# A change to a kernel

A Trainium2 kernel in Tile for eight cores. Each change is traced through the code before it is run; then its result is given, and at the end why.

## The inputs

From the reference program:

~~~python
kernel_name = 'mk_seq_preln_d1_jaxref_r2_58f5d5'
~~~

The reference program's inputs, by name, type and shape, before any split over the cores:

~~~text
L0_attn_hidden_states: bfloat16 [4, 1024, 1024]
L0_attn_Wq: bfloat16 [1024, 1024]
L0_attn_bq: bfloat16 [1024]
L0_attn_Wk: bfloat16 [1024, 1024]
L0_attn_bk: bfloat16 [1024]
L0_attn_Wv: bfloat16 [1024, 1024]
L0_attn_bv: bfloat16 [1024]
L0_ffn_weight: bfloat16 [1024, 1024]
L0_ffn_scale_weight: bfloat16 [1024]
L0_ffn_bias: bfloat16 [1024]
~~~

## The kernel

This version passes the check below.

~~~python
import concourse.bass as bass
from concourse import mybir
from concourse.masks import make_identity
from concourse.kernels.custom_comms.mesh import (
    tile_mesh_allgather_device,
    tile_mesh_alltoall_device,
)
F32 = mybir.dt.float32
BF = mybir.dt.bfloat16
ALU = mybir.AluOpType
ACT = mybir.ActivationFunctionType
AX = mybir.AxisListType
GROUP = [list(range(8))]
HEADS = ("core_b", "hbm")
def input_shard_spec():
    return {
        "L0_attn_hidden_states": ("core_a", None, None),
        "L0_attn_Wq": (None, HEADS),
        "L0_attn_Wk": (None, HEADS),
        "L0_attn_Wv": (None, HEADS),
        "L0_attn_bq": (HEADS,),
        "L0_attn_bk": (HEADS,),
        "L0_attn_bv": (HEADS,),
    }
def kernel(tc, ins, outs):
    nc = tc.nc
    x = ins["L0_attn_hidden_states"]
    out = outs[0]
    P = 128
    with (
        tc.sbuf_pool(name="const", bufs=1) as cp,
        tc.sbuf_pool(name="work", bufs=1) as wp,
        tc.sbuf_pool(name="stream", bufs=3) as sp,
        tc.psum_pool(name="psum", bufs=2) as pp,
    ):
        def ps(tag, shape, dt, bufs):
            return pp.tile(shape, dt, name=tag, tag=tag, bufs=bufs)
        ident = cp.tile([P, P], BF, name="ident")
        make_identity(nc, ident[:])
        blk1 = cp.tile([P, 2, 2, 8], BF, name="blk1")
        nc.vector.memset(blk1[:], 0.0)
        for p in range(2):
            for m in range(2):
                for s in range(2):
                    c = 4 * p + 2 * m + s
                    nc.vector.memset(blk1[64 * s : 64 * s + 64, p, m, c : c + 1], 1.0)
        iota1 = cp.tile([P, 64], BF, name="iota1")
        nc.gpsimd.iota(iota1[:], pattern=[[1, 64]], base=1, channel_multiplier=0,
                       allow_small_or_imprecise_dtypes=True)
        mhalf = cp.tile([P, 8], F32, name="mhalf")
        nc.vector.memset(mhalf[:], -0.5)
        W = {}
        for k in "qkv":
            W[k] = cp.tile([P, 8, 256], BF, name="w" + k)
        def load_w(k):
            nc.scalar.dma_start(out=W[k][:], in_=ins["L0_attn_W" + k].rearrange("(a p) c -> p a c", p=P))
        def load_x(p, t):
            xx = sp.tile([P, 1024], BF, name="xt", tag="xt", bufs=4)
            nc.sync.dma_start(out=xx[:], in_=x[p, t * P : (t + 1) * P, :])
            return xx
        xt0 = [load_x(0, t) for t in range(4)]
        load_w("q")
        brow = cp.tile([P, 2, 2], BF, name="brow")
        with nc.allow_non_contiguous_dma(reason="small bias columns"):
            nc.scalar.dma_start(out=brow[:, 0, :], in_=ins["L0_attn_bq"].rearrange("(m p) -> p m", p=P))
            nc.scalar.dma_start(out=brow[:, 1, :], in_=ins["L0_attn_bk"].rearrange("(m p) -> p m", p=P))
        bcol = cp.tile([P, 2, 2], F32, name="bcol")
        nc.vector.tensor_copy(bcol[:], brow[:])
        load_w("k")
        load_w("v")
        pid = nc.sync.partition_id()
        col0 = (pid % 4) * 256
        bvb = cp.tile([P, 256], BF, name="bvb")
        fbb = cp.tile([P, 1024], BF, name="fbb")
        scl_b = cp.tile([P, 8], BF, name="scl_b")
        scl = cp.tile([P, 8], F32, name="scl")
        def layer_norm(src, dst):
            st = sp.tile([P, 2, 6], F32, name="st")
            for c in range(2):
                nc.vector.bn_stats(st[:, c, :], src[:, c * 512 : (c + 1) * 512])
            mv = sp.tile([P, 2], F32, name="mv")
            nc.vector.bn_aggr(mv[:], st[:])
            rs2 = sp.tile([P, 1], F32, name="rs2")
            nc.vector.tensor_scalar(mv[:, 1:2], mv[:, 1:2], 1e-5, None, op0=ALU.add)
            nc.gpsimd.tensor_tensor(rs2[:], mv[:, 1:2], mhalf[:, 0:1], op=ALU.pow)
            nc.vector.tensor_scalar(dst, src, mv[:, 0:1], rs2[:, 0:1], op0=ALU.subtract, op1=ALU.mult)
        def transpose8(src, dst3, eng):
            tp = ps("tp", [P, 8, P], BF, 2)
            for a in range(8):
                nc.tensor.transpose(tp[:, a, :], src[:, a * P : (a + 1) * P], ident[:])
            if eng == 0:
                nc.vector.tensor_copy(dst3, tp[:])
            else:
                nc.scalar.copy(dst3, tp[:])
        pts = [cp.tile([P, 8, 256], BF, name=f"pt{i}") for i in range(2)]
        for t in pts:
            nc.gpsimd.memset(t[64:128, 0, 0:128], 0.0)
            nc.gpsimd.memset(t[0:64, 0, 128:256], 0.0)
        QA = cp.tile([65, 4, 1024], BF, name="QA")
        KA = cp.tile([65, 4, 1024], BF, name="KA")
        nc.gpsimd.memset(KA[64:65, :, :], 1.0)
        VAs = [cp.tile([P, 8, 4, 65], BF, name=f"VA{i}") for i in range(2)]
        for t in VAs:
            nc.gpsimd.memset(t[:, :, :, 64:65], 1.0)
        gblk = [cp.tile([P, P], BF, name=f"gblk{i}") for i in range(2)]
        for t in gblk:
            nc.gpsimd.memset(t[:], 0.0)
        def vkeys(j):
            return slice(j * P - 64, j * P + 64)
        def big(name):
            return sp.tile([P, 8, 1024], BF, name=name, tag="big", bufs=2)
        xnT = [None, None]
        QT = [wp.tile([P, 2, 1024], BF, name=f"QT{i}") for i in range(2)]
        KT = [wp.tile([P, 2, 1024], BF, name=f"KT{i}") for i in range(2)]
        ul = [wp.tile([P, 8, 256], BF, name=f"ul{i}") for i in range(2)]
        q2s = [None, None]
        nmx = [wp.tile([P, 4, 8], BF, name=f"nmx{i}") for i in range(2)]
        def ln_x(p):
            xnT[p] = big(f"xnT{p}")
            for t in range(8):
                xx = xt0[t] if p == 0 and t < 4 else load_x(p, t)
                xn = sp.tile([P, 1024], BF, name="xn", tag="xn", bufs=2)
                layer_norm(xx[:], xn[:])
                transpose8(xn[:], xnT[p][:, :, t * P : (t + 1) * P], 1)
        def proj(p, k, bi, dst):
            for n in range(2):
                for m in range(2):
                    acc = ps("mm", [P, 512], F32, 2)
                    for a in range(8):
                        nc.tensor.matmul(acc[:], W[k][:, a, m * P : (m + 1) * P],
                                         xnT[p][:, a, n * 512 : (n + 1) * 512], start=a == 0, stop=a == 7)
                    d = slice(n * 512, (n + 1) * 512)
                    nc.scalar.activation(dst[:, m, d], acc[:], ACT.Identity, bias=bcol[:, bi, m : m + 1])
                    if k == "q":
                        nc.scalar.activation(q2s[p][:, m, d], acc[:], ACT.Square, bias=bcol[:, bi, m : m + 1])
        def do_q(p):
            q2s[p] = sp.tile([P, 2, 1024], BF, name="q2", tag="t4", bufs=3)
            proj(p, "q", 0, QT[p])
        def qa(p):
            for s in range(2):
                nc.sync.dma_start(out=QA[0:64, s::2, :], in_=QT[p][64 * s : 64 * s + 64, :, :])
        def do_k(p):
            proj(p, "k", 1, KT[p])
        def ka(p):
            for s in range(2):
                nc.sync.dma_start(out=KA[0:64, s::2, :], in_=KT[p][64 * s : 64 * s + 64, :, :])
        def do_v(p):
            for j in range(8):
                acc = ps("mm", [P, 512], F32, 2)
                for a in range(8):
                    if j == 0:
                        for s in range(2):
                            nc.tensor.matmul(acc[64 * s : 64 * s + 64, 0:256], xnT[p][:, a, 960 * s : 960 * s + 64],
                                             W["v"][:, a, :], start=a == 0, stop=a == 7)
                    else:
                        nc.tensor.matmul(acc[:, 0:256], xnT[p][:, a, vkeys(j)], W["v"][:, a, :],
                                         start=a == 0, stop=a == 7)
                nc.scalar.copy(VAs[p][:, j, :, 0:64], acc[:, 0:256].rearrange("p (h d) -> p h d", d=64))
        def pass1(p):
            for m in range(2):
                for i in range(4):
                    accs = [ps("sc", [P, 512], F32, 3) for _ in range(2)]
                    for bb in range(2):
                        b = 2 * i + bb
                        for s in range(2):
                            q = QT[p][64 * s : 64 * s + 64, m, b * P : (b + 1) * P]
                            o = accs[s][:, bb * 256 : (bb + 1) * 256]
                            kk = KT[p][64 * s : 64 * s + 64, m, :]
                            if b == 0:
                                nc.tensor.matmul(o[:, 64:256], q, kk[:, 0:192], start=True, stop=True)
                                nc.tensor.matmul(o[:, 0:64], q, kk[:, 0:64], start=True, stop=True)
                            elif b == 7:
                                nc.tensor.matmul(o[:, 0:192], q, kk[:, 832:1024], start=True, stop=True)
                                nc.tensor.matmul(o[:, 192:256], q, kk[:, 960:1024], start=True, stop=True)
                            else:
                                nc.tensor.matmul(o, q, kk[:, b * P - 64 : b * P + 192], start=True, stop=True)
                    for s in range(2):
                        nc.vector.tensor_reduce(nmx[p][:, 2 * m + s, 2 * i : 2 * i + 2],
                                                accs[s][:].rearrange("p (b k) -> p b k", k=256),
                                                axis=AX.X, op=ALU.max, negate=True)
        def maxrow(p):
            for m in range(2):
                tpm = ps("tp", [P, 8, P], BF, 2)
                nc.tensor.transpose(tpm[0:16, 0, :], nmx[p][:, 2 * m : 2 * m + 2, :].rearrange("p h b -> p (h b)"),
                                    ident[:])
                nmT = sp.tile([16, P], BF, name="nmT", bufs=2)
                nc.vector.tensor_copy(nmT[:], tpm[0:16, 0, :])
                nc.sync.dma_start(out=QA[64:65, 2 * m : 2 * m + 2, :].rearrange("o h (b q) -> o (h b) q", q=P),
                                  in_=nmT[:])
        def pass2(p):
            VA = VAs[p]
            for h in range(4):
                pt = pts[h % 2]
                for i in range(4):
                    acc = ps("sc", [P, 512], F32, 3)
                    for jj in range(2):
                        j = 2 * i + jj
                        o = acc[:, jj * 256 : (jj + 1) * 256]
                        if j == 0:
                            for s in range(2):
                                nc.tensor.matmul(o[64 * s : 64 * s + 64, s * P : (s + 1) * P],
                                                 KA[:, h, 960 * s : 960 * s + 64], QA[:, h, 896 * s : 896 * s + P],
                                                 start=True, stop=True)
                        else:
                            nc.tensor.matmul(o, KA[:, h, vkeys(j)], QA[:, h, (j - 1) * P : (j + 1) * P],
                                             start=True, stop=True)
                    if i == 0:
                        nc.scalar.activation(pt[0:64, 0, 0:128], acc[0:64, 0:128], ACT.Exp, scale=0.125)
                        nc.scalar.activation(pt[64:128, 0, 128:256], acc[64:128, 128:256], ACT.Exp, scale=0.125)
                        nc.scalar.activation(pt[:, 1, :], acc[:, 256:512], ACT.Exp, scale=0.125)
                    else:
                        nc.scalar.activation(pt[:, 2 * i : 2 * i + 2, :].rearrange("p a k -> p (a k)"), acc[:],
                                             ACT.Exp, scale=0.125)
                for i in range(2):
                    pv = ps("pv", [P, 4, 65], F32, 1)
                    for bb in range(4):
                        b = 4 * i + bb
                        nc.tensor.matmul(pv[:, bb, :], pt[:, b, (0 if b == 0 else 128) : (128 if b == 0 else 256)],
                                         VA[:, b, h, :], start=True, stop=False)
                        j = (b + 1) % 8
                        hs = 128 if b == 7 else 0
                        nc.tensor.matmul(pv[:, bb, :], pt[:, j, hs : hs + 128], VA[:, j, h, :], start=False, stop=True)
                    rv = sp.tile([P, 4, 1], F32, name="rv")
                    nc.vector.reciprocal(rv[:], pv[:, :, 64:65])
                    nc.vector.tensor_tensor(ul[p][:, 4 * i : 4 * i + 4, h * 64 : h * 64 + 64], pv[:, :, 0:64],
                                            rv[:].to_broadcast([P, 4, 64]), op=ALU.mult)
        def norms():
            n2 = wp.tile([8, 1024], F32, name="n2")
            for n in range(2):
                acc = ps("mm", [P, 512], F32, 2)
                for p in range(2):
                    for m in range(2):
                        nc.tensor.matmul(acc[0:8, :], blk1[:, p, m, :], q2s[p][:, m, n * 512 : (n + 1) * 512],
                                         start=p == 0 and m == 0, stop=p == 1 and m == 1)
                nc.scalar.copy(n2[:, n * 512 : (n + 1) * 512], acc[0:8, :])
            return n2
        def topk(n2):
            m8 = wp.tile([8, 64], F32, name="m8")
            nw = [sp.tile([8, 1024], F32, name="nw", tag="t4", bufs=3) for i in range(2)]
            src = n2
            for r in range(8):
                nc.vector.max(m8[:, r * 8 : r * 8 + 8], src[:])
                if r < 7:
                    nc.vector.match_replace(nw[r % 2][:], m8[:, r * 8 : r * 8 + 8], src[:], -1.0)
                    src = nw[r % 2]
            mask = nw[0]
            nc.vector.tensor_scalar(mask[:], n2[:], m8[:, 61:62], None, op0=ALU.is_ge)
            nc.vector.memset(mask[:, 0:1], 1.0)
            nc.vector.memset(mask[:, 1023:1024], 1.0)
            rank = nw[1]
            nc.vector.tensor_tensor_scan(rank[:], mask[:], mask[:], 0.0, op0=ALU.add, op1=ALU.max)
            nc.vector.scalar_tensor_tensor(mask[:], rank[:], 64.0, mask[:], op0=ALU.is_le, op1=ALU.mult)
            rk = wp.tile([8, 1024], BF, name="rk")
            nc.vector.tensor_tensor(rk[:], rank[:], mask[:], op=ALU.mult)
            tpr = ps("tp", [P, 8, P], BF, 2)
            for b in range(8):
                nc.tensor.transpose(tpr[:, b, 0:8], rk[:, b * P : (b + 1) * P], ident[0:8, 0:8])
            rkT = wp.tile([P, 2, 8, 4, 1], BF, name="rkT")
            nc.vector.tensor_copy(rkT[:, :, :, :, 0], tpr[:, :, 0:8].rearrange("p b (u h) -> p u b h", h=4))
            nmk = wp.tile([P, 2, 8, 4, 1], BF, name="nmk")
            nc.vector.tensor_scalar(nmk[:], rkT[:], 0.0, None, op0=ALU.is_equal)
            return rkT, nmk
        def onehot(p):
            S = wp.tile([P, 8, 4, 64], BF, name=f"S{p}")
            for b in range(8):
                nc.vector.tensor_tensor(S[:, b], rkT[:, p, b].to_broadcast([P, 4, 64]),
                                        iota1[:].unsqueeze(1).to_broadcast([P, 4, 64]), op=ALU.is_equal)
            return S
        def global_a(p, S):
            gout = []
            for m in range(2):
                tpq = ps("tp", [P, 8, P], BF, 2)
                for b in range(8):
                    nc.tensor.transpose(tpq[:, b, :], QT[p][:, m, b * P : (b + 1) * P], ident[:])
                Qk = sp.tile([P, 8, P], BF, name="Qk", bufs=1)
                nc.scalar.copy(Qk[:], tpq[:])
                tps = ps("tp", [P, 8, P], BF, 2)
                for b in range(8):
                    nc.tensor.transpose(tps[:, b, :], S[:, b, 2 * m : 2 * m + 2, :].rearrange("p h g -> p (h g)"),
                                        ident[:])
                ST = sp.tile([P, 8, P], BF, name="ST", bufs=4)
                nc.scalar.copy(ST[:], tps[:])
                qg = ps("mm", [P, 512], F32, 2)
                for b in range(8):
                    nc.tensor.matmul(qg[:, 0:128], Qk[:, b, :],
                                     S[:, b, 2 * m : 2 * m + 2, :].rearrange("p h g -> p (h g)"),
                                     start=b == 0, stop=b == 7)
                QgT = sp.tile([P, 64], BF, name="QgT", bufs=2)
                for s in range(2):
                    nc.scalar.copy(QgT[64 * s : 64 * s + 64, :], qg[64 * s : 64 * s + 64, 64 * s : 64 * s + 64])
                gm = sp.tile([P, 2], F32, name="gm", bufs=2)
                accs = []
                for n in range(2):
                    acc = ps("sc", [P, 512], F32, 3)
                    accs.append(acc)
                    for s in range(2):
                        hp = slice(64 * s, 64 * s + 64)
                        nc.tensor.matmul(acc[hp, :], QgT[hp, :], KT[p][hp, m, n * 512 : (n + 1) * 512],
                                         start=True, stop=True)
                    nc.vector.tensor_reduce(gm[:, n : n + 1], acc[:], axis=AX.X, op=ALU.max)
                gb = sp.tile([P, 1], F32, name="gb", bufs=2)
                nc.vector.tensor_tensor(gb[:], gm[:, 0:1], gm[:, 1:2], op=ALU.max)
                gn = sp.tile([P, 1], F32, name="gn", bufs=2)
                nc.vector.tensor_scalar(gn[:], gb[:], -0.125, None, op0=ALU.mult)
                Pg = sp.tile([P, 1024], BF, name="Pg", bufs=2)
                gs = sp.tile([P, 2], F32, name="gs", bufs=2)
                for n in range(2):
                    nc.scalar.activation(Pg[:, n * 512 : (n + 1) * 512], accs[n][:], ACT.Exp, bias=gn[:, 0:1],
                                         scale=0.125, accum_out=gs[:, n : n + 1])
                gt = sp.tile([P, 1], F32, name="gt", bufs=2)
                nc.vector.tensor_tensor(gt[:], gs[:, 0:1], gs[:, 1:2], op=ALU.add)
                gr = sp.tile([P, 1], F32, name="gr", bufs=2)
                nc.vector.reciprocal(gr[:], gt[:])
                tpg = ps("tp", [P, 8, P], BF, 2)
                for j in range(8):
                    if j == 0:
                        for s in range(2):
                            nc.tensor.transpose(tpg[64 * s : 64 * s + 64, 0, :], Pg[:, 960 * s : 960 * s + 64], ident[:])
                    else:
                        nc.tensor.transpose(tpg[:, j, :], Pg[:, vkeys(j)], ident[:])
                PgT = sp.tile([P, 8, P], BF, name="PgT", bufs=1)
                nc.vector.tensor_copy(PgT[:], tpg[:])
                gc = ps("mm", [P, 512], F32, 2)
                for j in range(8):
                    nc.tensor.matmul(gc[:, 0:128].rearrange("p (h d) -> p h d", d=64), PgT[:, j, :],
                                     VAs[p][:, j, 2 * m : 2 * m + 2, 0:64], start=j == 0, stop=j == 7)
                gb2 = gblk2[p][m]
                for s in range(2):
                    hp = slice(64 * s, 64 * s + 64)
                    nc.vector.tensor_scalar(gb2[hp, hp], gc[hp, hp], gr[hp, :], None, op0=ALU.mult)
                gout.append((ST, gb2))
            return gout
        gblk2 = [gblk, [cp.tile([P, P], BF, name=f"gblkb{i}") for i in range(2)]]
        for t in gblk2[1]:
            nc.gpsimd.memset(t[:], 0.0)
        def load_xs(p):
            xs = wp.tile([P, 8, 256], BF, name=f"xs{p}")
            nc.sync.dma_start(out=xs[:], in_=x[p].rearrange("(b t) c -> t b c", t=P)[:, :, bass.ds(col0, 256)])
            return xs
        def addb(xs):
            nc.gpsimd.tensor_tensor(xs[:], xs[:], bvb[:].unsqueeze(1).to_broadcast([P, 8, 256]), op=ALU.add)
        def combine(p, xsb, gout):
            ux = ul[p][:].rearrange("p b (h d) -> p b h d", d=64)
            snd = sp.tile([P, 8, 256], BF, name="snd", tag="snd", bufs=1)
            for i in range(2):
                for b in range(4 * i, 4 * i + 4):
                    nc.gpsimd.tensor_tensor(ux[:, b], ux[:, b], nmk[:, p, b].to_broadcast([P, 4, 64]), op=ALU.mult)
                bs = slice(4 * i, 4 * i + 4)
                nc.gpsimd.tensor_tensor(ul[p][:, bs, :], ul[p][:, bs, :], xsb[:, bs, :], op=ALU.add)
                for m in range(2):
                    ST, gb2 = gout[m]
                    sc = ps("mm", [P, 512], F32, 2)
                    for bb in range(4):
                        nc.tensor.matmul(sc[:, bb * P : (bb + 1) * P], ST[:, 4 * i + bb, :], gb2[:],
                                         start=True, stop=True)
                    nc.vector.tensor_tensor(snd[:, bs, m * P : (m + 1) * P],
                                            sc[:].rearrange("p (b f) -> p b f", f=P),
                                            ul[p][:, bs, m * P : (m + 1) * P], op=ALU.add)
            rcv = sp.tile([P, 8, 256], BF, name="rcv", tag="rcv", bufs=1)
            tile_mesh_alltoall_device(tc, rcv[:], snd[:], replica_groups=GROUP)
            return rcv
        def prep_w():
            wT = big("wT")
            for o in range(8):
                wn = sp.tile([P, 1024], BF, name="wn", tag="wn", bufs=2)
                nc.scalar.dma_start(out=wn[:], in_=ins["L0_ffn_weight"][o * P : (o + 1) * P, :])
                nc.gpsimd.tensor_scalar(wn[:], wn[:], scl[:, o : o + 1], 0.0, op0=ALU.mult, op1=ALU.add)
                transpose8(wn[:], wT[:, :, o * P : (o + 1) * P], 1)
            return wT
        def ffn(p, rcv):
            for j in range(2):
                x1 = rcv[:, 4 * j : 4 * j + 4, :].rearrange("p r f -> p (r f)")
                xn2 = sp.tile([P, 1024], BF, name="xn2", bufs=1)
                layer_norm(x1, xn2[:])
                x2T = sp.tile([P, 8, P], BF, name="x2T", bufs=2)
                transpose8(xn2[:], x2T[:], 1)
                x1b = sp.tile([P, 1024], F32, name="x1b", tag="t4", bufs=3)
                nc.gpsimd.tensor_tensor(x1b[:], x1, fbb[:], op=ALU.add)
                ob = sp.tile([P, 1024], BF, name="ob", bufs=2)
                for hf in range(2):
                    acc = ps("mm", [P, 512], F32, 2)
                    hs = slice(hf * 512, (hf + 1) * 512)
                    for a in range(8):
                        nc.tensor.matmul(acc[:], x2T[:, a, :], wT[:, a, hs], start=a == 0, stop=a == 7)
                    nc.vector.tensor_tensor(ob[:, hs], acc[:], x1b[:, hs], op=ALU.add)
                every = big("every")
                tile_mesh_allgather_device(tc, every[:], ob[:], "R P F -> S P R F", replica_groups=GROUP)
                nc.sync.dma_start(out=out[2 * j + p].rearrange("(r t) c -> t r c", t=P), in_=every[:])
        with tc.manual_schedule(engines={mybir.EngineType.Pool, mybir.EngineType.SP}):
            ln_x(0)
            do_q(0)
            qa(0)
            do_k(0)
            ka(0)
            do_v(0)
            with nc.allow_non_contiguous_dma(reason="scale columns"):
                nc.scalar.dma_start(out=scl_b[:], in_=ins["L0_ffn_scale_weight"].rearrange("(a p) -> p a", p=P))
            nc.scalar.dma_start(out=bvb[:], in_=ins["L0_attn_bv"][:].partition_broadcast(P))
            nc.scalar.dma_start(out=fbb[:], in_=ins["L0_ffn_bias"][:].partition_broadcast(P))
            ln_x(1)
            do_q(1)
            n2 = norms()
            pass1(0)
            maxrow(0)
            rkT, nmk = topk(n2)
            do_k(1)
            do_v(1)
            nc.vector.tensor_copy(scl[:], scl_b[:])
            xs = [load_xs(p) for p in range(2)]
            for p in range(2):
                addb(xs[p])
            pass2(0)
            wT = prep_w()
            qa(1)
            ka(1)
            S0 = onehot(0)
            g0 = global_a(0, S0)
            rcv0 = combine(0, xs[0], g0)
            pass1(1)
            maxrow(1)
            S1 = onehot(1)
            g1 = global_a(1, S1)
            ffn(0, rcv0)
            pass2(1)
            rcv1 = combine(1, xs[1], g1)
            ffn(1, rcv1)
~~~

## The check

Each version is built for the chip and then run in the instruction-level simulator with its race detector on. The run must end, and the outputs must be finite and agree with the reference within bounds. A version can fail by a data race, a semaphore race, a deadlock, NaN or inf, wrong values, a read of memory that it has not written, or a refusal by the build. The simulator fills memory that was never written with NaN and refuses most reads of bytes that still belong to an earlier tile. Tile gives a tile its slot at its first write; tiles of one tag take their slots in the order in which the code first writes them, while other ready work may be reordered; a deadlock over slots is found when the kernel is built. The race detector takes semaphore waits and drains, with what follows from them, as order. Queue order serves between TensorE's matmuls and transposes, except in the row-tile case below; on another engine it does not order a compute instruction's write after an earlier compute instruction's read, whatever the distance. It also counts as data races, when nothing orders them, two engines on one PSUM bank and 32-partition quadrant, reads included; two matmuls from different row tiles of one tiling mode into one bank and quadrant; and two Pool instructions in which different Q7 cores both read or both write the same 16 partitions, the cores being counted from each operand's start partition. A wait on an engine's compute instruction covers its earlier compute instructions. Most reads of SBUF or PSUM bytes last written under another tensor's name are refused, padding included.

## Change 1, to the kernel above

~~~diff
--- before.py
+++ after.py
@@ -32,18 +32,25 @@
         tc.sbuf_pool(name="work", bufs=1) as wp,
         tc.sbuf_pool(name="stream", bufs=3) as sp,
         tc.psum_pool(name="psum", bufs=2) as pp,
+        tc.tile_pool(name="dram", bufs=1, space=bass.MemoryType.DRAM) as dp,
     ):
         def ps(tag, shape, dt, bufs):
             return pp.tile(shape, dt, name=tag, tag=tag, bufs=bufs)
         ident = cp.tile([P, P], BF, name="ident")
         make_identity(nc, ident[:])
-        blk1 = cp.tile([P, 2, 2, 8], BF, name="blk1")
-        nc.vector.memset(blk1[:], 0.0)
-        for p in range(2):
-            for m in range(2):
-                for s in range(2):
-                    c = 4 * p + 2 * m + s
-                    nc.vector.memset(blk1[64 * s : 64 * s + 64, p, m, c : c + 1], 1.0)
+        strip = cp.tile([P, 64], BF, name="strip")
+        nc.vector.memset(strip[:], 0.0)
+        for s in range(2):
+            nc.vector.memset(strip[64 * s : 64 * s + 64, 31 + s : 32 + s], 1.0)
+        pfx = cp.tile([32, 32], BF, name="pfx")
+        nc.vector.memset(pfx[:], 0.0)
+        for c in (8, 16, 24):
+            nc.vector.tensor_tensor(pfx[:, c:32], pfx[:, c:32], ident[0:32, 0 : 32 - c], op=ALU.add)
+        forced = cp.tile([32, 256], F32, name="forced")
+        nc.vector.memset(forced[:], 0.0)
+        nc.vector.memset(forced[:, 255:256], 1.0)
+        nc.vector.memset(forced[0:24, 255:256], 0.0)
+        nc.vector.memset(forced[0:8, 0:1], 1.0)
         iota1 = cp.tile([P, 64], BF, name="iota1")
         nc.gpsimd.iota(iota1[:], pattern=[[1, 64]], base=1, channel_multiplier=0,
                        allow_small_or_imprecise_dtypes=True)
@@ -122,8 +129,9 @@
                 xn = sp.tile([P, 1024], BF, name="xn", tag="xn", bufs=2)
                 layer_norm(xx[:], xn[:])
                 transpose8(xn[:], xnT[p][:, :, t * P : (t + 1) * P], 1)
-        def proj(p, k, bi, dst):
-            for n in range(2):
+                yield
+        def proj(p, k, bi, dst, halves=(0, 1)):
+            for n in halves:
                 for m in range(2):
                     acc = ps("mm", [P, 512], F32, 2)
                     for a in range(8):
@@ -133,14 +141,16 @@
                     nc.scalar.activation(dst[:, m, d], acc[:], ACT.Identity, bias=bcol[:, bi, m : m + 1])
                     if k == "q":
                         nc.scalar.activation(q2s[p][:, m, d], acc[:], ACT.Square, bias=bcol[:, bi, m : m + 1])
-        def do_q(p):
+                    yield
+        def alloc_q2(p):
             q2s[p] = sp.tile([P, 2, 1024], BF, name="q2", tag="t4", bufs=3)
-            proj(p, "q", 0, QT[p])
+        def do_q(p, halves=(0, 1)):
+            return proj(p, "q", 0, QT[p], halves)
         def qa(p):
             for s in range(2):
                 nc.sync.dma_start(out=QA[0:64, s::2, :], in_=QT[p][64 * s : 64 * s + 64, :, :])
         def do_k(p):
-            proj(p, "k", 1, KT[p])
+            return proj(p, "k", 1, KT[p])
         def ka(p):
             for s in range(2):
                 nc.sync.dma_start(out=KA[0:64, s::2, :], in_=KT[p][64 * s : 64 * s + 64, :, :])
@@ -156,10 +166,11 @@
                         nc.tensor.matmul(acc[:, 0:256], xnT[p][:, a, vkeys(j)], W["v"][:, a, :],
                                          start=a == 0, stop=a == 7)
                 nc.scalar.copy(VAs[p][:, j, :, 0:64], acc[:, 0:256].rearrange("p (h d) -> p h d", d=64))
+                yield
         def pass1(p):
             for m in range(2):
                 for i in range(4):
-                    accs = [ps("sc", [P, 512], F32, 3) for _ in range(2)]
+                    accs = [ps("sc", [P, 512], F32, 2), ps("gs", [P, 512], F32, 2)]
                     for bb in range(2):
                         b = 2 * i + bb
                         for s in range(2):
@@ -178,21 +189,26 @@
                         nc.vector.tensor_reduce(nmx[p][:, 2 * m + s, 2 * i : 2 * i + 2],
                                                 accs[s][:].rearrange("p (b k) -> p b k", k=256),
                                                 axis=AX.X, op=ALU.max, negate=True)
-        def maxrow(p):
+                    yield
+                maxrow(p, m)
+        def maxrow(p, m):
+            tpm = ps("tp", [P, 8, P], BF, 2)
+            nc.tensor.transpose(tpm[0:16, 0, :], nmx[p][:, 2 * m : 2 * m + 2, :].rearrange("p h b -> p (h b)"),
+                                ident[:])
+            nmT = sp.tile([16, P], BF, name="nmT", bufs=4)
+            nc.vector.tensor_copy(nmT[:], tpm[0:16, 0, :])
+            nmTs[p, m] = nmT
+        nmTs = {}
+        def put_max(p):
             for m in range(2):
-                tpm = ps("tp", [P, 8, P], BF, 2)
-                nc.tensor.transpose(tpm[0:16, 0, :], nmx[p][:, 2 * m : 2 * m + 2, :].rearrange("p h b -> p (h b)"),
-                                    ident[:])
-                nmT = sp.tile([16, P], BF, name="nmT", bufs=2)
-                nc.vector.tensor_copy(nmT[:], tpm[0:16, 0, :])
                 nc.sync.dma_start(out=QA[64:65, 2 * m : 2 * m + 2, :].rearrange("o h (b q) -> o (h b) q", q=P),
-                                  in_=nmT[:])
+                                  in_=nmTs[p, m][:])
         def pass2(p):
             VA = VAs[p]
             for h in range(4):
                 pt = pts[h % 2]
                 for i in range(4):
-                    acc = ps("sc", [P, 512], F32, 3)
+                    acc = ps("sc", [P, 512], F32, 2)
                     for jj in range(2):
                         j = 2 * i + jj
                         o = acc[:, jj * 256 : (jj + 1) * 256]
@@ -211,8 +227,11 @@
                     else:
                         nc.scalar.activation(pt[:, 2 * i : 2 * i + 2, :].rearrange("p a k -> p (a k)"), acc[:],
                                              ACT.Exp, scale=0.125)
+                    if i % 2:
+                        yield
                 for i in range(2):
-                    pv = ps("pv", [P, 4, 65], F32, 1)
+                    pvb = ps("mm", [P, 512], F32, 2)
+                    pv = pvb[:, 0:260].rearrange("p (b d) -> p b d", d=65)
                     for bb in range(4):
                         b = 4 * i + bb
                         nc.tensor.matmul(pv[:, bb, :], pt[:, b, (0 if b == 0 else 128) : (128 if b == 0 else 256)],
@@ -222,133 +241,165 @@
                         nc.tensor.matmul(pv[:, bb, :], pt[:, j, hs : hs + 128], VA[:, j, h, :], start=False, stop=True)
                     rv = sp.tile([P, 4, 1], F32, name="rv")
                     nc.vector.reciprocal(rv[:], pv[:, :, 64:65])
+                    nc.vector.tensor_tensor(rv[:], rv[:], nmk[:, p, 4 * i : 4 * i + 4, h], op=ALU.mult)
                     nc.vector.tensor_tensor(ul[p][:, 4 * i : 4 * i + 4, h * 64 : h * 64 + 64], pv[:, :, 0:64],
                                             rv[:].to_broadcast([P, 4, 64]), op=ALU.mult)
+                    yield
+                if h % 2:
+                    hs = slice((h // 2) * P, (h // 2 + 1) * P)
+                    nc.gpsimd.tensor_tensor(ul[p][:, :, hs], ul[p][:, :, hs], xs[p][:, :, hs], op=ALU.add)
         def norms():
-            n2 = wp.tile([8, 1024], F32, name="n2")
-            for n in range(2):
-                acc = ps("mm", [P, 512], F32, 2)
-                for p in range(2):
-                    for m in range(2):
-                        nc.tensor.matmul(acc[0:8, :], blk1[:, p, m, :], q2s[p][:, m, n * 512 : (n + 1) * 512],
-                                         start=p == 0 and m == 0, stop=p == 1 and m == 1)
-                nc.scalar.copy(n2[:, n * 512 : (n + 1) * 512], acc[0:8, :])
+            n2 = wp.tile([32, 256], F32, name="n2")
+            acc = ps("mm", [P, 512], F32, 2)
+            k = 0
+            for p in range(2):
+                for m in range(2):
+                    for c in range(4):
+                        o = 8 * c + 4 * p + 2 * m
+                        nc.tensor.matmul(acc[0:32, 0:256], strip[:, 31 - o : 63 - o],
+                                         q2s[p][:, m, c * 256 : (c + 1) * 256], start=k == 0, stop=k == 15)
+                        k += 1
+            nc.scalar.copy(n2[:], acc[0:32, 0:256])
             return n2
+        cdram = dp.tile([32, 64], F32, name="cdram")
+        rkT = wp.tile([P, 2, 8, 4, 1], BF, name="rkT")
+        nmk = wp.tile([P, 2, 8, 4, 1], F32, name="nmk")
         def topk(n2):
-            m8 = wp.tile([8, 64], F32, name="m8")
-            nw = [sp.tile([8, 1024], F32, name="nw", tag="t4", bufs=3) for i in range(2)]
-            src = n2
-            for r in range(8):
-                nc.vector.max(m8[:, r * 8 : r * 8 + 8], src[:])
-                if r < 7:
-                    nc.vector.match_replace(nw[r % 2][:], m8[:, r * 8 : r * 8 + 8], src[:], -1.0)
-                    src = nw[r % 2]
+            nw = [wp.tile([32, 256], F32, name=f"nw{i}") for i in range(2)]
+            def rounds(src, dst):
+                for r in range(8):
+                    nc.vector.max(dst[:, r * 8 : r * 8 + 8], src[:])
+                    if r < 7:
+                        nc.vector.match_replace(nw[r % 2][:], dst[:, r * 8 : r * 8 + 8], src[:], -1.0)
+                        src = nw[r % 2]
+                    yield
+            c64 = wp.tile([32, 64], F32, name="c64")
+            yield from rounds(n2, c64)
+            nc.sync.dma_start(out=cdram[:], in_=c64[:])
+            cand = wp.tile([32, 256], F32, name="cand")
+            for c in range(4):
+                (nc.sync if c % 2 else nc.scalar).dma_start(
+                    out=cand[8 * c : 8 * c + 8, :].rearrange("r (c k) -> r c k", k=64),
+                    in_=cdram[:].rearrange("(c r) k -> r c k", r=8))
+            for _ in range(9):
+                yield
+            m8 = wp.tile([32, 64], F32, name="m8")
+            yield from rounds(cand, m8)
             mask = nw[0]
-            nc.vector.tensor_scalar(mask[:], n2[:], m8[:, 61:62], None, op0=ALU.is_ge)
-            nc.vector.memset(mask[:, 0:1], 1.0)
-            nc.vector.memset(mask[:, 1023:1024], 1.0)
+            nc.vector.scalar_tensor_tensor(mask[:], n2[:], m8[:, 61:62], forced[:], op0=ALU.is_ge, op1=ALU.max)
             rank = nw[1]
             nc.vector.tensor_tensor_scan(rank[:], mask[:], mask[:], 0.0, op0=ALU.add, op1=ALU.max)
-            nc.vector.scalar_tensor_tensor(mask[:], rank[:], 64.0, mask[:], op0=ALU.is_le, op1=ALU.mult)
-            rk = wp.tile([8, 1024], BF, name="rk")
-            nc.vector.tensor_tensor(rk[:], rank[:], mask[:], op=ALU.mult)
+            cnt = wp.tile([32, 1], BF, name="cnt")
+            nc.vector.tensor_copy(cnt[:], rank[:, 255:256])
+            acc = ps("mm", [P, 512], F32, 2)
+            nc.tensor.matmul(acc[0:32, 0:1], pfx[:], cnt[:], start=True, stop=True)
+            off = wp.tile([32, 1], F32, name="off")
+            nc.vector.tensor_copy(off[:], acc[0:32, 0:1])
+            nc.vector.scalar_tensor_tensor(rank[:], rank[:], off[:, 0:1], mask[:], op0=ALU.add, op1=ALU.mult)
+            rk = wp.tile([32, 256], BF, name="rk")
+            nc.vector.scalar_tensor_tensor(rk[:], rank[:], 64.0, rank[:], op0=ALU.is_le, op1=ALU.mult)
             tpr = ps("tp", [P, 8, P], BF, 2)
+            for f in range(2):
+                nc.tensor.transpose(tpr[:, f, 0:32], rk[:, f * P : (f + 1) * P], ident[0:32, 0:32])
+            for p in range(2):
+                nc.vector.tensor_copy(rkT[:, p, :, :, 0].rearrange("q (c f) h -> q f c h", f=2),
+                                      tpr[:, 0:2, 0:32].rearrange("q f (c u h) -> q u f c h", u=2, h=4)[:, p])
+            nc.vector.tensor_scalar(nmk[:], rkT[:], 0.0, None, op0=ALU.is_equal)
+            yield
+        Ss = [wp.tile([P, 8, 4, 64], BF, name=f"S{p}") for p in range(2)]
+        def onehot(p):
             for b in range(8):
-                nc.tensor.transpose(tpr[:, b, 0:8], rk[:, b * P : (b + 1) * P], ident[0:8, 0:8])
-            rkT = wp.tile([P, 2, 8, 4, 1], BF, name="rkT")
-            nc.vector.tensor_copy(rkT[:, :, :, :, 0], tpr[:, :, 0:8].rearrange("p b (u h) -> p u b h", h=4))
-            nmk = wp.tile([P, 2, 8, 4, 1], BF, name="nmk")
-            nc.vector.tensor_scalar(nmk[:], rkT[:], 0.0, None, op0=ALU.is_equal)
-            return rkT, nmk
-        def onehot(p):
-            S = wp.tile([P, 8, 4, 64], BF, name=f"S{p}")
+                nc.vector.tensor_tensor(Ss[p][:, b], rkT[:, p, b].to_broadcast([P, 4, 64]),
+                                        iota1[:].unsqueeze(1).to_broadcast([P, 4, 64]), op=ALU.is_equal)
+        STs = {}
+        def qtok(p, m):
+            tpq = ps("tp", [P, 8, P], BF, 2)
             for b in range(8):
-                nc.vector.tensor_tensor(S[:, b], rkT[:, p, b].to_broadcast([P, 4, 64]),
-                                        iota1[:].unsqueeze(1).to_broadcast([P, 4, 64]), op=ALU.is_equal)
-            return S
-        def global_a(p, S):
-            gout = []
-            for m in range(2):
-                tpq = ps("tp", [P, 8, P], BF, 2)
-                for b in range(8):
-                    nc.tensor.transpose(tpq[:, b, :], QT[p][:, m, b * P : (b + 1) * P], ident[:])
-                Qk = sp.tile([P, 8, P], BF, name="Qk", bufs=1)
-                nc.scalar.copy(Qk[:], tpq[:])
-                tps = ps("tp", [P, 8, P], BF, 2)
-                for b in range(8):
-                    nc.tensor.transpose(tps[:, b, :], S[:, b, 2 * m : 2 * m + 2, :].rearrange("p h g -> p (h g)"),
-                                        ident[:])
-                ST = sp.tile([P, 8, P], BF, name="ST", bufs=4)
-                nc.scalar.copy(ST[:], tps[:])
-                qg = ps("mm", [P, 512], F32, 2)
-                for b in range(8):
-                    nc.tensor.matmul(qg[:, 0:128], Qk[:, b, :],
-                                     S[:, b, 2 * m : 2 * m + 2, :].rearrange("p h g -> p (h g)"),
-                                     start=b == 0, stop=b == 7)
-                QgT = sp.tile([P, 64], BF, name="QgT", bufs=2)
-                for s in range(2):
-                    nc.scalar.copy(QgT[64 * s : 64 * s + 64, :], qg[64 * s : 64 * s + 64, 64 * s : 64 * s + 64])
-                gm = sp.tile([P, 2], F32, name="gm", bufs=2)
-                accs = []
-                for n in range(2):
-                    acc = ps("sc", [P, 512], F32, 3)
-                    accs.append(acc)
-                    for s in range(2):
-                        hp = slice(64 * s, 64 * s + 64)
-                        nc.tensor.matmul(acc[hp, :], QgT[hp, :], KT[p][hp, m, n * 512 : (n + 1) * 512],
-                                         start=True, stop=True)
-                    nc.vector.tensor_reduce(gm[:, n : n + 1], acc[:], axis=AX.X, op=ALU.max)
-                gb = sp.tile([P, 1], F32, name="gb", bufs=2)
-                nc.vector.tensor_tensor(gb[:], gm[:, 0:1], gm[:, 1:2], op=ALU.max)
-                gn = sp.tile([P, 1], F32, name="gn", bufs=2)
-                nc.vector.tensor_scalar(gn[:], gb[:], -0.125, None, op0=ALU.mult)
-                Pg = sp.tile([P, 1024], BF, name="Pg", bufs=2)
-                gs = sp.tile([P, 2], F32, name="gs", bufs=2)
-                for n in range(2):
-                    nc.scalar.activation(Pg[:, n * 512 : (n + 1) * 512], accs[n][:], ACT.Exp, bias=gn[:, 0:1],
-                                         scale=0.125, accum_out=gs[:, n : n + 1])
-                gt = sp.tile([P, 1], F32, name="gt", bufs=2)
-                nc.vector.tensor_tensor(gt[:], gs[:, 0:1], gs[:, 1:2], op=ALU.add)
-                gr = sp.tile([P, 1], F32, name="gr", bufs=2)
-                nc.vector.reciprocal(gr[:], gt[:])
-                tpg = ps("tp", [P, 8, P], BF, 2)
-                for j in range(8):
-                    if j == 0:
-                        for s in range(2):
-                            nc.tensor.transpose(tpg[64 * s : 64 * s + 64, 0, :], Pg[:, 960 * s : 960 * s + 64], ident[:])
-                    else:
-                        nc.tensor.transpose(tpg[:, j, :], Pg[:, vkeys(j)], ident[:])
-                PgT = sp.tile([P, 8, P], BF, name="PgT", bufs=1)
-                nc.vector.tensor_copy(PgT[:], tpg[:])
-                gc = ps("mm", [P, 512], F32, 2)
-                for j in range(8):
-                    nc.tensor.matmul(gc[:, 0:128].rearrange("p (h d) -> p h d", d=64), PgT[:, j, :],
-                                     VAs[p][:, j, 2 * m : 2 * m + 2, 0:64], start=j == 0, stop=j == 7)
-                gb2 = gblk2[p][m]
+                nc.tensor.transpose(tpq[:, b, :], QT[p][:, m, b * P : (b + 1) * P], ident[:])
+            Qk = sp.tile([P, 8, P], BF, name="Qk", bufs=2)
+            nc.scalar.copy(Qk[:], tpq[:])
+            return Qk
+        def global_a(p, m):
+            S = Ss[p]
+            Qk = qtok(p, m)
+            yield
+            qg = ps("mm", [P, 512], F32, 2)
+            for b in range(8):
+                nc.tensor.matmul(qg[:, 0:128], Qk[:, b, :],
+                                 S[:, b, 2 * m : 2 * m + 2, :].rearrange("p h g -> p (h g)"),
+                                 start=b == 0, stop=b == 7)
+            QgT = sp.tile([P, 64], BF, name="QgT", bufs=2)
+            for s in range(2):
+                nc.vector.tensor_copy(QgT[64 * s : 64 * s + 64, :], qg[64 * s : 64 * s + 64, 64 * s : 64 * s + 64])
+            yield
+            gm = sp.tile([P, 2], F32, name="gm", bufs=2)
+            accs = []
+            for n in range(2):
+                acc = ps("gs", [P, 512], F32, 2)
+                accs.append(acc)
                 for s in range(2):
                     hp = slice(64 * s, 64 * s + 64)
-                    nc.vector.tensor_scalar(gb2[hp, hp], gc[hp, hp], gr[hp, :], None, op0=ALU.mult)
-                gout.append((ST, gb2))
-            return gout
+                    nc.tensor.matmul(acc[hp, :], QgT[hp, :], KT[p][hp, m, n * 512 : (n + 1) * 512],
+                                     start=True, stop=True)
+                nc.vector.tensor_reduce(gm[:, n : n + 1], acc[:], axis=AX.X, op=ALU.max)
+            gn = sp.tile([P, 1], F32, name="gn", bufs=2)
+            nc.vector.tensor_scalar(gn[:], gm[:, 0:1], gm[:, 1:2], -0.125, op0=ALU.max, op1=ALU.mult)
+            yield
+            tps = ps("tp", [P, 8, P], BF, 2)
+            for b in range(8):
+                nc.tensor.transpose(tps[:, b, :], S[:, b, 2 * m : 2 * m + 2, :].rearrange("p h g -> p (h g)"),
+                                    ident[:])
+            ST = sp.tile([P, 8, P], BF, name="ST", bufs=4)
+            nc.scalar.copy(ST[:], tps[:])
+            yield
+            Pg = sp.tile([P, 1024], BF, name="Pg", bufs=2)
+            gs = sp.tile([P, 2], F32, name="gs", bufs=2)
+            for n in range(2):
+                nc.scalar.activation(Pg[:, n * 512 : (n + 1) * 512], accs[n][:], ACT.Exp, bias=gn[:, 0:1],
+                                     scale=0.125, accum_out=gs[:, n : n + 1])
+            gt = sp.tile([P, 1], F32, name="gt", bufs=2)
+            nc.vector.tensor_tensor(gt[:], gs[:, 0:1], gs[:, 1:2], op=ALU.add)
+            gr = sp.tile([P, 1], F32, name="gr", bufs=2)
+            nc.vector.reciprocal(gr[:], gt[:])
+            yield
+            tpg = ps("tp", [P, 8, P], BF, 2)
+            for j in range(8):
+                if j == 0:
+                    for s in range(2):
+                        nc.tensor.transpose(tpg[64 * s : 64 * s + 64, 0, :], Pg[:, 960 * s : 960 * s + 64], ident[:])
+                else:
+                    nc.tensor.transpose(tpg[:, j, :], Pg[:, vkeys(j)], ident[:])
+            PgT = sp.tile([P, 8, P], BF, name="PgT", bufs=2)
+            nc.vector.tensor_copy(PgT[:], tpg[:])
+            yield
+            gc = ps("mm", [P, 512], F32, 2)
+            for j in range(8):
+                nc.tensor.matmul(gc[:, 0:128].rearrange("p (h d) -> p h d", d=64), PgT[:, j, :],
+                                 VAs[p][:, j, 2 * m : 2 * m + 2, 0:64], start=j == 0, stop=j == 7)
+            gb2 = gblk2[p][m]
+            for s in range(2):
+                hp = slice(64 * s, 64 * s + 64)
+                nc.vector.tensor_scalar(gb2[hp, hp], gc[hp, hp], gr[hp, :], None, op0=ALU.mult)
+            STs[p, m] = (ST, gb2)
+            yield
         gblk2 = [gblk, [cp.tile([P, P], BF, name=f"gblkb{i}") for i in range(2)]]
         for t in gblk2[1]:
             nc.gpsimd.memset(t[:], 0.0)
+        xs = [wp.tile([P, 8, 256], BF, name=f"xs{p}") for p in range(2)]
         def load_xs(p):
-            xs = wp.tile([P, 8, 256], BF, name=f"xs{p}")
-            nc.sync.dma_start(out=xs[:], in_=x[p].rearrange("(b t) c -> t b c", t=P)[:, :, bass.ds(col0, 256)])
-            return xs
-        def addb(xs):
-            nc.gpsimd.tensor_tensor(xs[:], xs[:], bvb[:].unsqueeze(1).to_broadcast([P, 8, 256]), op=ALU.add)
-        def combine(p, xsb, gout):
-            ux = ul[p][:].rearrange("p b (h d) -> p b h d", d=64)
+            nc.sync.dma_start(out=xs[p][:], in_=x[p].rearrange("(b t) c -> t b c", t=P)[:, :, bass.ds(col0, 256)])
+        def addb(p):
+            for b in range(0, 8, 2):
+                nc.gpsimd.tensor_tensor(xs[p][:, b : b + 2], xs[p][:, b : b + 2],
+                                        bvb[:].unsqueeze(1).to_broadcast([P, 2, 256]), op=ALU.add)
+                yield
+        rcvs = [None, None]
+        def combine(p):
             snd = sp.tile([P, 8, 256], BF, name="snd", tag="snd", bufs=1)
-            for i in range(2):
-                for b in range(4 * i, 4 * i + 4):
-                    nc.gpsimd.tensor_tensor(ux[:, b], ux[:, b], nmk[:, p, b].to_broadcast([P, 4, 64]), op=ALU.mult)
-                bs = slice(4 * i, 4 * i + 4)
-                nc.gpsimd.tensor_tensor(ul[p][:, bs, :], ul[p][:, bs, :], xsb[:, bs, :], op=ALU.add)
-                for m in range(2):
-                    ST, gb2 = gout[m]
+            for m in range(2):
+                for i in range(2):
+                    bs = slice(4 * i, 4 * i + 4)
+                    ST, gb2 = STs[p, m]
                     sc = ps("mm", [P, 512], F32, 2)
                     for bb in range(4):
                         nc.tensor.matmul(sc[:, bb * P : (bb + 1) * P], ST[:, 4 * i + bb, :], gb2[:],
@@ -358,21 +409,22 @@
                                             ul[p][:, bs, m * P : (m + 1) * P], op=ALU.add)
             rcv = sp.tile([P, 8, 256], BF, name="rcv", tag="rcv", bufs=1)
             tile_mesh_alltoall_device(tc, rcv[:], snd[:], replica_groups=GROUP)
-            return rcv
+            rcvs[p] = rcv
         def prep_w():
-            wT = big("wT")
             for o in range(8):
                 wn = sp.tile([P, 1024], BF, name="wn", tag="wn", bufs=2)
                 nc.scalar.dma_start(out=wn[:], in_=ins["L0_ffn_weight"][o * P : (o + 1) * P, :])
                 nc.gpsimd.tensor_scalar(wn[:], wn[:], scl[:, o : o + 1], 0.0, op0=ALU.mult, op1=ALU.add)
                 transpose8(wn[:], wT[:, :, o * P : (o + 1) * P], 1)
-            return wT
-        def ffn(p, rcv):
+                yield
+        def ffn(p):
+            rcv = rcvs[p]
             for j in range(2):
                 x1 = rcv[:, 4 * j : 4 * j + 4, :].rearrange("p r f -> p (r f)")
                 xn2 = sp.tile([P, 1024], BF, name="xn2", bufs=1)
                 layer_norm(x1, xn2[:])
                 x2T = sp.tile([P, 8, P], BF, name="x2T", bufs=2)
+                yield
                 transpose8(xn2[:], x2T[:], 1)
                 x1b = sp.tile([P, 1024], F32, name="x1b", tag="t4", bufs=3)
                 nc.gpsimd.tensor_tensor(x1b[:], x1, fbb[:], op=ALU.add)
@@ -383,44 +435,55 @@
                     for a in range(8):
                         nc.tensor.matmul(acc[:], x2T[:, a, :], wT[:, a, hs], start=a == 0, stop=a == 7)
                     nc.vector.tensor_tensor(ob[:, hs], acc[:], x1b[:, hs], op=ALU.add)
+                    yield
                 every = big("every")
                 tile_mesh_allgather_device(tc, every[:], ob[:], "R P F -> S P R F", replica_groups=GROUP)
                 nc.sync.dma_start(out=out[2 * j + p].rearrange("(r t) c -> t r c", t=P), in_=every[:])
-        with tc.manual_schedule(engines={mybir.EngineType.Pool, mybir.EngineType.SP}):
-            ln_x(0)
-            do_q(0)
-            qa(0)
-            do_k(0)
-            ka(0)
-            do_v(0)
+                yield
+        def run(*gens):
+            gens = [iter(g) for g in gens]
+            while gens:
+                for g in list(gens):
+                    if next(g, END) is END:
+                        gens.remove(g)
+        def chain(*gens):
+            for g in gens:
+                yield from g
+        def call(f, *a):
+            f(*a)
+            yield
+        END = object()
+        def late_loads():
             with nc.allow_non_contiguous_dma(reason="scale columns"):
                 nc.scalar.dma_start(out=scl_b[:], in_=ins["L0_ffn_scale_weight"].rearrange("(a p) -> p a", p=P))
             nc.scalar.dma_start(out=bvb[:], in_=ins["L0_attn_bv"][:].partition_broadcast(P))
             nc.scalar.dma_start(out=fbb[:], in_=ins["L0_ffn_bias"][:].partition_broadcast(P))
-            ln_x(1)
-            do_q(1)
+        with tc.manual_schedule(engines={mybir.EngineType.Pool, mybir.EngineType.SP}):
+            g = ln_x(0)
+            alloc_q2(0)
+            for _ in range(4):
+                next(g)
+            run(g, chain(do_q(0, (0,))))
+            run(do_q(0, (1,)))
+            qa(0)
+            late_loads()
+            run(ln_x(1), chain(do_k(0), call(ka, 0), do_v(0)))
+            alloc_q2(1)
+            run(do_q(1))
             n2 = norms()
-            pass1(0)
-            maxrow(0)
-            rkT, nmk = topk(n2)
-            do_k(1)
-            do_v(1)
             nc.vector.tensor_copy(scl[:], scl_b[:])
-            xs = [load_xs(p) for p in range(2)]
             for p in range(2):
-                addb(xs[p])
-            pass2(0)
-            wT = prep_w()
+                load_xs(p)
+            wT = big("wT")
+            run(topk(n2), chain(pass1(0), call(put_max, 0), pass1(1)), chain(do_k(1), do_v(1)),
+                chain(addb(0), addb(1), prep_w()))
+            for p in range(2):
+                onehot(p)
+            run(pass2(0), global_a(0, 0), global_a(0, 1))
             qa(1)
             ka(1)
-            S0 = onehot(0)
-            g0 = global_a(0, S0)
-            rcv0 = combine(0, xs[0], g0)
-            pass1(1)
-            maxrow(1)
-            S1 = onehot(1)
-            g1 = global_a(1, S1)
-            ffn(0, rcv0)
-            pass2(1)
-            rcv1 = combine(1, xs[1], g1)
-            ffn(1, rcv1)
+            put_max(1)
+            combine(0)
+            run(pass2(1), global_a(1, 0), global_a(1, 1))
+            run(ffn(0), call(combine, 1))
+            run(ffn(1))
~~~

### Trace

1. Hunks in order.
   - DRAM pool `dp` is added. `blk1` gives way to `strip`, `pfx` and `forced`.
   - `ln_x`, `proj`, `do_v`, `pass1` and `pass2` become generators.
   - `alloc_q2` is split out. `pass1` uses PSUM tags `sc` (2) and `gs` (2).
   - `maxrow` is split from `put_max`, and `nmT` has 4 slots.
   - `pass2` puts `pv` in tag `mm`, folds `nmk` into `rv` and adds `xs` on Pool.
   - `norms` and `topk` work on [32, 256] with a trip through `cdram`.
   - `global_a` is per `m`. `Qk` and `PgT` get 2 slots.
   - `combine` loses its Pool work and stores `rcvs[p]`.
   - `ffn` yields. The schedule interleaves through `run`.

2. PSUM total: `mm` 2, `tp` 2 (8*128*2 = 2048 B), `sc` 2, `gs` 2, which is 8 banks of 2 KiB. The old 2+2+3+1 is also 8. It fits exactly, and `pvb[:, 0:260]` is 1040 B of one bank.

3. Norms. Does `strip[:, 31 - o : 63 - o]` hit the right row? The ones sit at column 31+s, so the output row is o+s. For c=0, p=0, m=0 the rows are 0 and 1; for c=3, p=1, m=1, o=30 and the rows are 30 and 31. All 16 matmuls form one group with start at k=0 and stop at k=15, and zeros are added elsewhere. Correct.

4. Top-k. Row 8c+r holds chunk c of head row r. `c64` is each chunk's best 64, stored to `cdram`. Each `cand[8c:8c+8]` then reads all four chunks of its eight rows, so every one of the 32 rows is written. Column 61 is the 62nd largest, as before. `forced` ends with column 0 set in rows 0..7 and column 255 only in rows 24..31, which are tokens 0 and 1023.
   `pfx[k, k+8]`, `[k, k+16]` and `[k, k+24]` are one, so `off` sums the earlier chunks' counts. A chunk count of about 64 is exact in bf16. Then (rank+off)*mask is cut at 64. The block is b = 2c+f, which the `"(c f)"` rearrange matches. Values hold.

5. Is `nw[0]` overwritten too early? Round 6 writes `nw[0]`, round 7's max reads it, and only afterwards does `mask` write it. Tile tracks this, and the DRAM tile too.

6. Trace order of first reads. After four `next(g)`, tiles 0..3 of `xnT[0]` exist, which is what `do_q(0, (0,))` reads (columns 0..511). The second half follows the rest of `ln_x(0)`. In the large `run`, `do_k(1)` has 4 yields, while `pass1(1)` starts only after 8 yields of `pass1(0)` and a `put_max` turn; `KT[1]` is written by then. `nmk`, `xs` and `Ss` are all traced before `pass2(0)`. Nothing is read before its writer.

7. Tag `big` has 2 slots: `xnT0`, `xnT1`, then `wT`. `prep_w` starts after eight `addb` turns, and the readers of `xnT0` end with `do_v(0)`. A slot is free.

8. Do the two interleaved `global_a` calls block on `gs`? Call (0,0) writes both slots in turn 3. Call (0,1) wants two more in that same turn, while the Exp that frees the first pair is traced in turn 5. That Exp needs `accs`, `gn` and a `Pg` slot of 2, none of which comes after (0,1)'s `gs` tiles. PE, ScalarE and VectorE are not listed in `manual_schedule`, so the Exp can be placed first. This closes. `ST` has 4 slots for four (p, m) pairs, and `Pg`, `QgT` and `gm` have 2 each.

9. Operands. The Pool add on `ul` and `xs` is all SBUF. `nmk` is F32 as `rv` is, with shape [P, 4, 1]. The tensor_scalar with `gm` columns is a [P, 1] scalar plus an immediate. No GpSimd operand lies in PSUM, which the Trainium skill's PSUM page forbids.

10. The tail: `run(ffn(0), call(combine, 1))`. Trip one: `ffn(0)` traces `layer_norm(x1, xn2[:])` for j=0 and stops at its first yield. Next, `combine(1)` runs whole, including `rcv = sp.tile([P, 8, 256], BF, name="rcv", tag="rcv", bufs=1)` and the all-to-all that writes it. Trip two: `ffn(0)` goes on with `nc.gpsimd.tensor_tensor(x1b[:], x1, fbb[:], op=ALU.add)`, where `x1` is the first half of `rcvs[0]`. Later, j=1 reads the second half in bn_stats, in the normalising tensor_scalar and in another Pool add.

11. Can `rcv` for p=1 get a slot? Tag `rcv` has one slot, held by p=0's tile until its last reader. Four groups of readers are traced after the all-to-all. In the earlier order `ffn(0, rcv0)` was complete before `combine(1, ...)`, so the release preceded the new write.

12. Can a reordering rescue it, as in step 8? Two of the remaining readers are `nc.gpsimd` adds, and Pool is in `manual_schedule(engines={Pool, SP})`, so Pool keeps traced order. If the all-to-all's write to `rcv` is issued on Pool, it waits for the release, the release waits for the `x1b` adds, and these stand behind it on Pool. That is a cycle with no schedule out.

13. If instead it is on SP alone, the `x1b` add for j=0 could run. For j=1 the add on Pool follows the all-gather of j=0, and that helper's work on SP, if any, would stand behind the blocked all-to-all, closing the cycle again if Pool waits on it. The helper's issuing engine is not printed. The two engines pinned to code order are the ones its communication would plausibly use.

14. `snd` also has one slot, but `snd` of p=1 waits only for the first all-to-all's reads, traced earlier. That one closes.

15. Weighing: the arithmetic, PSUM count, first reads and `gs` ordering all close. The single `rcv` slot, requested in the middle of `ffn(0)` with Pool held to code order, is the one fault found. It would be met when the build allocates slots, before any run. The remaining doubt is the unprinted engine of the helper. The forecast is a deadlock over the `rcv` slot.

Verdict before the run: it deadlocks (chance of passing: 22 in 100).

### Result

The version deadlocked.

~~~text
concourse.bass_interp.DeadlockException: Deadlock detected!
Tile rcv_2006 (needed by I-2008, InstRemoteDMABroadcastHostgenTriggerAnt from custom_comms/mesh.py::135) is waiting for a slot of tag 'rcv' (without tag= or offset=, a tile's tag is its name) of pool 'stream' (bufs=1); all of that tag's slots are held by rcv_1628.
If the tiles on a line above must be live at the same time, raise bufs= for their tag or give some of them another tag.
Core 0, ins I-2009, InstRegisterAlu from custom_comms/mesh.py::135 deadlocked waiting for instruction I-2008, InstRemoteDMABroadcastHostgenTriggerAnt from custom_comms/mesh.py::135 to start in instruction I-2009
Core 0, ins I-2011, InstRemoteDMABroadcastHostgenTriggerAnt from custom_comms/mesh.py::144 deadlocked waiting for instruction I-2008, InstRemoteDMABroadcastHostgenTriggerAnt from custom_comms/mesh.py::135 to complete in instruction I-2011
Core 0, ins I-2011, InstRemoteDMABroadcastHostgenTriggerAnt from custom_comms/mesh.py::144 deadlocked waiting for instruction I-2009, InstRegisterAlu from custom_comms/mesh.py::135 to start in instruction I-2011
Core 0, ins I-2012, InstRemoteWaitInc from custom_comms/mesh.py::156 deadlocked waiting for instruction I-2011, InstRemoteDMABroadcastHostgenTriggerAnt from custom_comms/mesh.py::144 to complete in instruction I-2012
Core 0, ins I-2012, InstRemoteWaitInc from custom_comms/mesh.py::156 deadlocked waiting for instruction I-2008, InstRemoteDMABroadcastHostgenTriggerAnt from custom_comms/mesh.py::135 to start in instruction I-2012
Core 0, ins I-2024, InstTensorTensor from kernel.py::430 deadlocked waiting for instruction I-2012, InstRemoteWaitInc from custom_comms/mesh.py::156 to start in instruction I-2024
Core 0, ins I-2035, InstTensorTensor from kernel.py::437 deadlocked waiting for instruction I-2024, InstTensorTensor from kernel.py::430 to complete in instruction I-2035
[cut]
~~~

## Trying a fix

Steps 11 and 12 found this fault: rcv_2006 needs the only slot, held by rcv_1628; trigger I-2008 cannot start, and the TensorTensors I-2024 and I-2035 are stuck behind it. The message is cut. A second slot breaks the cycle and keeps the interleaving of ffn(0) with combine(1).

~~~diff
--- before.py
+++ after.py
@@ -408,5 +408,5 @@
                                             sc[:].rearrange("p (b f) -> p b f", f=P),
                                             ul[p][:, bs, m * P : (m + 1) * P], op=ALU.add)
-            rcv = sp.tile([P, 8, 256], BF, name="rcv", tag="rcv", bufs=1)
+            rcv = sp.tile([P, 8, 256], BF, name="rcv", tag="rcv", bufs=2)
             tile_mesh_alltoall_device(tc, rcv[:], snd[:], replica_groups=GROUP)
             rcvs[p] = rcv
~~~

Only two rcv tiles exist, so each now has its own slot and the second all-to-all no longer waits for the first tile's release. The cost is 4096 B per partition; the printed tiles then total about 199 KiB of roughly 208 KiB, without the helpers' own buffers. The remaining risks are that space, two all-to-alls with no all-gather between them, and a value or race fault elsewhere in the large change that the deadlock hid. Chance of passing: 80 in 100.

The patched version passed the check.

The run confirms that a second `rcv` slot removes the deadlock and that the space sufficed; it does not show which order the engines take, and the patched version was not run on a chip. The patch cures the fault for the check and keeps the interleaving, giving up 4096 B per partition. Tracing `combine(1)` after `ffn(0)` would be another place to mend, at the price of that interleaving.

## Why change 1 failed

The deciding rule comes from the code and the message: a one-slot tile is not released until its last readers have run, so its successor's write must not stand, on an engine held to code order, ahead of those readers.

In the earlier kernel `ffn(0, rcv0)` was traced whole before `combine(1, xs[1], g1)`, so every reader of the first tile preceded the write to the second.

On a chip. The build stops while the instructions are being ordered, so no program exists and nothing reaches a chip.

The trace in hindsight. Step 12 decided it, and steps 10 and 11 had laid out the trace order and the reader groups. Step 12's condition that the write is issued on Pool, and step 13's remark on the engines the communication would "plausibly use", rested on helper lines that are not printed. The result bears out step 12's cycle: the message has the add wait for the collective's instructions to start. Step 13's alternative on SP alone was not needed. Step 14 closed `snd`, and the patched version passed with its one slot unchanged.

To carry over. When generators interleave a producer of a one-slot tile with the remaining readers of its predecessor, check whether those readers and the new write are issued on one engine in `manual_schedule`, since code order then forbids the readers to overtake the write.
